# Cross-attention prologue: staging of the raw K, Q and V projection weights and the semaphores of their loads

A Trainium2 kernel in raw Bass, reviewed for correctness before it was run.

## The reference

~~~python
import numpy as np
import jax
import jax.numpy as jnp
def _softmax(x, axis=-1):
    return jax.nn.softmax(x, axis=axis)
def _gelu(x):
    return jax.nn.gelu(x, approximate=True)
def _silu(x):
    return jax.nn.silu(x)
def _sigmoid(x):
    return jax.nn.sigmoid(x)
def _layernorm(x, axis=-1, eps=1e-05):
    m = jnp.mean(x, axis=axis, keepdims=True)
    v = jnp.var(x, axis=axis, keepdims=True)
    return (x - m) / jnp.sqrt(v + eps)
def _scatter_add(tgt, idx, src, axis=0):
    return tgt.at[idx].add(src)
def _segment_sum(src, seg, n):
    return jax.ops.segment_sum(src, seg, n)
kernel_name = 'mk_decoder_preln_d1_seqx_r2_96012c'
def setup_inputs(seed: int=0):
    np.random.seed(seed)
    _w = jnp.asarray
    def _rec_inputs():
        import jax
        import jax.numpy as jnp
        _rk = jax.random.key(seed)
        x = -0.0003929 + 0.9999 * jax.random.normal(jax.random.fold_in(_rk, 1), (8, 512, 512), jnp.float32)
        _lenS = 512 - jax.random.randint(jax.random.fold_in(_rk, 7), (8,), 0, max(1, 512 // 4) + 1, jnp.int32)
        _lenS2 = 512 - jax.random.randint(jax.random.fold_in(_rk, 8), (8,), 0, max(1, 512 // 4) + 1, jnp.int32)
        _ctx_768P = jax.random.normal(jax.random.fold_in(_rk, 11), (8, 16, 384), jnp.float32)
        _ctx_768c = jax.random.dirichlet(jax.random.fold_in(_rk, 511), 0.3 * jnp.ones((16,), jnp.float32), (8, 512))
        _ctx_768t = jnp.einsum('bsk,bkd->bsd', _ctx_768c, _ctx_768P)
        _ctx_768t = _ctx_768t * jax.lax.rsqrt(jnp.mean(jnp.square(_ctx_768t)) + 1e-12) * 0.953939
        ctx_768 = 0.00095986 + 0.999812 * (_ctx_768t + 0.3 * jax.random.normal(jax.random.fold_in(_rk, 611), (8, 512, 384), jnp.float32))
        _validS = jnp.arange(512)[None, :] < _lenS[:, None]
        _validS2 = jnp.arange(512)[None, :] < _lenS2[:, None]
        _causal = jnp.tril(jnp.ones((512, 512), dtype=bool))
        mask_BxS2_bf1 = jnp.ones((8, 512), dtype=bool)
        return (x, ctx_768, mask_BxS2_bf1)
    x, ctx_768, mask_BxS2_bf1 = _rec_inputs()
    def _L0_attn_setup():
        import jax, jax.numpy as jnp
        import numpy as np
        NUM_HEADS = 16
        HIDDEN = 512
        ATTN_DIM = 64
        HEAD_OUT = 64
        OUT_DIM = 512
        BATCH, SEQ = (2, 1024)
        def _split_heads(y, h):
            b, s, _ = y.shape
            return y.reshape(b, s, h, -1).transpose(0, 2, 1, 3)
        key = jax.random.key(seed)
        ks = jax.random.split(key, 9)
        s_in = 1.0 / np.sqrt(HIDDEN)
        s_o = 1.0 / np.sqrt(NUM_HEADS * HEAD_OUT)
        return {'x': jax.random.normal(ks[0], (BATCH, SEQ, HIDDEN), dtype=jnp.float32), 'Wq': jax.random.uniform(ks[1], (HIDDEN, NUM_HEADS * ATTN_DIM), jnp.float32, -s_in, s_in), 'bq': jax.random.uniform(ks[2], (NUM_HEADS * ATTN_DIM,), jnp.float32, -s_in, s_in), 'Wk': jax.random.uniform(ks[3], (HIDDEN, NUM_HEADS * ATTN_DIM), jnp.float32, -s_in, s_in), 'bk': jax.random.uniform(ks[4], (NUM_HEADS * ATTN_DIM,), jnp.float32, -s_in, s_in), 'Wv': jax.random.uniform(ks[5], (HIDDEN, NUM_HEADS * HEAD_OUT), jnp.float32, -s_in, s_in), 'bv': jax.random.uniform(ks[6], (HIDDEN, NUM_HEADS * HEAD_OUT)[1:], jnp.float32, -s_in, s_in), 'Wo': jax.random.uniform(ks[7], (NUM_HEADS * HEAD_OUT, OUT_DIM), jnp.float32, -s_o, s_o), 'bo': jax.random.uniform(ks[8], (OUT_DIM,), jnp.float32, -s_o, s_o)}
    _L0_attn_all = _L0_attn_setup()
    _L0_attn_in = {k: v for k, v in _L0_attn_all.items() if k in ('Wq', 'bq', 'Wk', 'bk', 'Wv', 'bv', 'Wo', 'bo')}
    del _L0_attn_all
    def _L0_xattn_setup():
        import jax, jax.numpy as jnp
        import numpy as np
        DIM = 512
        CTX_DIM = 384
        HEADS = 16
        key = jax.random.key(seed)
        ks = jax.random.split(key, 7)
        B, N, M = (4, 2048, 128)
        x = jax.random.normal(ks[0], (B, N, DIM), dtype=jnp.float32)
        context = jax.random.normal(ks[1], (B, M, CTX_DIM), dtype=jnp.float32)
        context_mask = jnp.ones((B, M), dtype=bool)
        s_d = 1.0 / np.sqrt(DIM)
        s_c = 1.0 / np.sqrt(CTX_DIM)
        Wq = jax.random.normal(ks[2], (DIM, DIM), dtype=jnp.float32) * s_d
        Wk = jax.random.normal(ks[3], (CTX_DIM, DIM), dtype=jnp.float32) * s_c
        Wv = jax.random.normal(ks[4], (CTX_DIM, DIM), dtype=jnp.float32) * s_c
        Wo = jax.random.normal(ks[5], (DIM, DIM), dtype=jnp.float32) * s_d
        return {'x': x, 'context': context, 'context_mask': context_mask, 'Wq': Wq, 'Wk': Wk, 'Wv': Wv, 'Wo': Wo}
    _L0_xattn_all = _L0_xattn_setup()
    _L0_xattn_in = {k: v for k, v in _L0_xattn_all.items() if k in ('Wq', 'Wk', 'Wv', 'Wo')}
    del _L0_xattn_all
    def _L0_ffn_setup():
        import jax, jax.numpy as jnp
        import numpy as np
        BLOCK = 32
        W_BITS = 4
        ACT_BITS = 16
        def act_qdq(x):
            qmax = 2.0 ** (ACT_BITS - 1) - 1.0
            scale = jnp.maximum(jnp.max(jnp.abs(x)) / qmax, 1e-12)
            return jnp.clip(jnp.round(x / scale), -qmax - 1.0, qmax) * scale
        def fixed_qdq_u16(x):
            scale = 1.0 / 65536.0
            return jnp.clip(jnp.round(x / scale), 0.0, 65535.0) * scale
        def lpbq_dequant(w):
            O, I = w.shape
            qmax = 2.0 ** (W_BITS - 1) - 1.0
            wb = w.reshape(O, I // BLOCK, BLOCK)
            s = jnp.maximum(jnp.max(jnp.abs(wb), axis=-1, keepdims=True) / qmax, 1e-12)
            wq = jnp.clip(jnp.round(wb / s), -qmax - 1.0, qmax) * s
            return wq.reshape(O, I)
        key = jax.random.key(seed)
        k1, k2, k3, k4 = jax.random.split(key, 4)
        B, S, H, I = (2, 2048, 512, 1536)
        x = jax.random.normal(k1, (B, S, H), jnp.float32)
        w_gate = jax.random.normal(k2, (I, H), jnp.float32) * 0.02
        w_up = jax.random.normal(k3, (I, H), jnp.float32) * 0.02
        w_down = jax.random.normal(k4, (H, I), jnp.float32) * 0.02
        return {'x': x, 'w_gate': w_gate, 'w_up': w_up, 'w_down': w_down}
    _L0_ffn_all = _L0_ffn_setup()
    _L0_ffn_in = {k: v for k, v in _L0_ffn_all.items() if k in ('w_gate', 'w_up', 'w_down')}
    del _L0_ffn_all
    return {'x': x, 'ctx_768': ctx_768, 'mask_BxS2_bf1': mask_BxS2_bf1, 'L0_attn_Wq': _L0_attn_in['Wq'], 'L0_attn_bq': _L0_attn_in['bq'], 'L0_attn_Wk': _L0_attn_in['Wk'], 'L0_attn_bk': _L0_attn_in['bk'], 'L0_attn_Wv': _L0_attn_in['Wv'], 'L0_attn_bv': _L0_attn_in['bv'], 'L0_attn_Wo': _L0_attn_in['Wo'], 'L0_attn_bo': _L0_attn_in['bo'], 'L0_xattn_Wq': _L0_xattn_in['Wq'], 'L0_xattn_Wk': _L0_xattn_in['Wk'], 'L0_xattn_Wv': _L0_xattn_in['Wv'], 'L0_xattn_Wo': _L0_xattn_in['Wo'], 'L0_ffn_w_gate': _L0_ffn_in['w_gate'], 'L0_ffn_w_up': _L0_ffn_in['w_up'], 'L0_ffn_w_down': _L0_ffn_in['w_down']}
def reference(x, ctx_768, mask_BxS2_bf1, L0_attn_Wq, L0_attn_bq, L0_attn_Wk, L0_attn_bk, L0_attn_Wv, L0_attn_bv, L0_attn_Wo, L0_attn_bo, L0_xattn_Wq, L0_xattn_Wk, L0_xattn_Wv, L0_xattn_Wo, L0_ffn_w_gate, L0_ffn_w_up, L0_ffn_w_down):
    import jax
    import jax.numpy as jnp
    def _L0_attn_ref(x, Wq, bq, Wk, bk, Wv, bv, Wo, bo):
        import jax, jax.numpy as jnp
        import numpy as np
        NUM_HEADS = 16
        HIDDEN = 512
        ATTN_DIM = 64
        HEAD_OUT = 64
        OUT_DIM = 512
        BATCH, SEQ = (2, 1024)
        def _split_heads(y, h):
            b, s, _ = y.shape
            return y.reshape(b, s, h, -1).transpose(0, 2, 1, 3)
        h = NUM_HEADS
        q = _split_heads(x @ Wq + bq, h)
        k = _split_heads(x @ Wk + bk, h)
        v = _split_heads(x @ Wv + bv, h)
        scale = 1.0 / jnp.sqrt(jnp.float32(ATTN_DIM))
        pattern = jnp.einsum('bhid,bhjd->bhij', k, q) * scale
        prob = jax.nn.softmax(pattern, axis=-2)
        out = jnp.einsum('bhis,bhid->bhsd', prob, v)
        b, _, s, dv = out.shape
        concat = out.transpose(0, 2, 1, 3).reshape(b, s, h * dv)
        return concat @ Wo + bo
    def _L0_xattn_ref(x, context, context_mask, Wq, Wk, Wv, Wo):
        import jax, jax.numpy as jnp
        import numpy as np
        DIM = 512
        CTX_DIM = 384
        HEADS = 16
        B, N, _ = x.shape
        M = context.shape[1]
        hd = DIM // HEADS
        scale = hd ** (-0.5)
        q = (x @ Wq).reshape(B, N, HEADS, hd).transpose(0, 2, 1, 3)
        k = (context @ Wk).reshape(B, M, HEADS, hd).transpose(0, 2, 1, 3)
        v = (context @ Wv).reshape(B, M, HEADS, hd).transpose(0, 2, 1, 3)
        scores = jnp.einsum('bhid,bhjd->bhij', q, k) * scale
        max_neg = -jnp.finfo(scores.dtype).max
        scores = jnp.where(context_mask[:, None, None, :], scores, max_neg)
        attn = jax.nn.softmax(scores, axis=-1)
        out = jnp.einsum('bhij,bhjd->bhid', attn, v)
        out = out.transpose(0, 2, 1, 3).reshape(B, N, DIM)
        return out @ Wo
    def _L0_ffn_ref(x, w_gate, w_up, w_down):
        import jax, jax.numpy as jnp
        import numpy as np
        BLOCK = 32
        W_BITS = 4
        ACT_BITS = 16
        def act_qdq(x):
            qmax = 2.0 ** (ACT_BITS - 1) - 1.0
            scale = jnp.maximum(jnp.max(jnp.abs(x)) / qmax, 1e-12)
            return jnp.clip(jnp.round(x / scale), -qmax - 1.0, qmax) * scale
        def fixed_qdq_u16(x):
            scale = 1.0 / 65536.0
            return jnp.clip(jnp.round(x / scale), 0.0, 65535.0) * scale
        def lpbq_dequant(w):
            O, I = w.shape
            qmax = 2.0 ** (W_BITS - 1) - 1.0
            wb = w.reshape(O, I // BLOCK, BLOCK)
            s = jnp.maximum(jnp.max(jnp.abs(wb), axis=-1, keepdims=True) / qmax, 1e-12)
            wq = jnp.clip(jnp.round(wb / s), -qmax - 1.0, qmax) * s
            return wq.reshape(O, I)
        x = act_qdq(x)
        up = act_qdq(x @ lpbq_dequant(w_up).T)
        gate = act_qdq(x @ lpbq_dequant(w_gate).T)
        sig = fixed_qdq_u16(jax.nn.sigmoid(gate))
        gate = act_qdq(gate * sig)
        o = act_qdq(gate * up)
        return o @ lpbq_dequant(w_down).T
    x = x + _L0_attn_ref(_layernorm(x, axis=-1), L0_attn_Wq, L0_attn_bq, L0_attn_Wk, L0_attn_bk, L0_attn_Wv, L0_attn_bv, L0_attn_Wo, L0_attn_bo)
    x = x + _L0_xattn_ref(_layernorm(x, axis=-1), ctx_768, mask_BxS2_bf1, L0_xattn_Wq, L0_xattn_Wk, L0_xattn_Wv, L0_xattn_Wo)
    x = x + _L0_ffn_ref(_layernorm(x, axis=-1), L0_ffn_w_gate, L0_ffn_w_up, L0_ffn_w_down)
    return x
_drawn_inputs = setup_inputs
def setup_inputs(seed=0):
    import zlib
    import numpy as np
    out = dict(_drawn_inputs(seed))
    spreads = {}
    factors = {'L0_attn_Wq': 8.0,
     'L0_attn_bq': 8.0,
     'L0_attn_Wk': 8.0,
     'L0_attn_bk': 64.0,
     'L0_attn_Wv': 3.863,
     'L0_attn_bv': 3.966,
     'L0_attn_Wo': 2.849,
     'L0_attn_bo': 11.436}
    for name, (base, spread) in spreads.items():
        noise = np.random.default_rng([zlib.crc32(name.encode()), seed]).standard_normal(out[name].shape)
        drawn = base * np.exp(spread * noise) if base else spread * noise
        out[name] = jnp.asarray(drawn.astype(out[name].dtype))
    for name, factor in factors.items():
        out[name] = (out[name] * factor).astype(out[name].dtype)
    return out
~~~

## The kernel before

This version passed the check below.

Parts that the change does not touch are left out, as marked.

~~~python
from contextlib import ExitStack
import concourse.bass as bass
from concourse import mybir
F32 = mybir.dt.float32
F32R = mybir.dt.float32r
I16 = mybir.dt.int16
U16 = mybir.dt.uint16
U8 = mybir.dt.uint8
ALU = mybir.AluOpType
ACT = mybir.ActivationFunctionType
AX_X = mybir.AxisListType.X
AX_XY = mybir.AxisListType.XY
RMAX = bass.bass_isa.ReduceOp.max
P = 128
B, S, D, CD = 8, 512, 512, 384
T = B * S
DK = D // P
CK = CD // P
NT = S // P
NH = 16
HB = B // 2
HD = 64
HP = NH // 2
XD = D // NH
XG = D // P
FF = 1536
FT = FF // P
CTX_TILES = D // P
BLK = 32
EPS = 1e-5
QMAX = 32767.0
WQMAX = 7.0
ONES = 3
BIG = float(2.0 ** 100)
class Space:
# ... lines 36 to 38 left out
    def sb(self, name, shape, dt=F32):
        return self.ctx.enter_context(self.nc.sbuf_tensor(f"{self.tag}_{name}", shape, dt))
    def ps(self, name, shape, dt=F32):
        return self.ctx.enter_context(self.nc.psum_tensor(f"{self.tag}_{name}", shape, dt))
    def sem(self, name):
        self.sems.append(self.nc.alloc_semaphore(f"{self.tag}_{name}"))
# ... lines 45 to 50 left out
class Dequant:
    STEPS = 6
# ... lines 53 to 100 left out
def self_attention_stage(nc, env):
# ... lines 102 to 104 left out
    KM, QM, VM = 0, 1, 2
    SCALE = HD ** -0.5
    N = B * HP
    LAST = N - HP
    DONE = LAST // HP * NT
    U = 8
    own = (slice(0, HD), slice(HD, P))
    other = (slice(HD, P), slice(0, HD))
    TR, AV, ER = 5, 6, 3
    EMPTY = (2, 6)
    PLAN = {True: {KM: (3, 3, 3, 3), QM: (0, 0, 0, 0, 6, 6), VM: (0, 0, 0, 0, 0, 0, 6, 6)},
            False: {KM: (5, 5, 2), QM: (0, 0, 3, 5, 4), VM: (0, 0, 0, 0, 0, 6, 6)}}
    with ExitStack() as ctx:
# ... lines 118 to 240 left out
        flat = lambda tile: tile.rearrange("p k t -> p (k t)")
        tail_raw = [flat(w_raw[:, m]) for m in range(3)] + [wo_raw[:, :], xr[:, 0], xr[:, 1], on[:, 0], on[:, 1]]
        tail_low = [(xh if p < DK else xl)[:, 0, p % DK] for p in range(HP)]
        tail_high = [flat(w[:, p // 6, p % 6 // 2, p % 2]) for p in range(HP)]
# ... lines 245 to 249 left out
        tail_xol = [xol[:, 0], xol[:, 1], ol[:, 0:DK], ol[:, DK:2 * DK]]
        block = ctx.enter_context(nc.Block())
        rows = lambda j: slice(j * P, (j + 1) * P)
        def out_weights(s, t):
# ... lines 254 to 268 left out
        def _(e):
            def load_raw(n):
                if n:
                    e.wait_ge(dve_w, 3 * n)
                for m in range(3):
                    e.dma_start(w_raw[:, m], weights[m][n]).then_inc(w_in, 16)
            def load_out_weights(k):
                if k:
                    e.wait_ge(dve_wo, k)
                e.dma_start(wo_raw[:, :], env["Wo"][k * P:(k + 1) * P, :]).then_inc(wo_in, 16)
            def store_split(n):
                e.wait_ge(act_w, 3 * n + 3)
                e.wait_ge(dve_w, 3 * n + 3)
                e.dma_start(wsp[n], f32(w[:, n % 2])).then_inc(w_out[n % 2], 16)
            def load_split(n):
# ... lines 284 to 377 left out
        def _(e):
            def split_weights(n, m):
                e.wait_ge(w_in, 48 * n + 48)
                if n >= 2:
                    e.wait_ge(pe_v, n - 1)
                    e.wait_ge(w_out[n % 2], 16 * (n // 2))
                nc.scalar.activation(w[:, n % 2, m, 0], w_raw[:, m], ACT.Copy,
                                     scale=SCALE if m == QM else 1.0).then_inc(act_w, 1)
            def split_out_weights(k):
                e.wait_ge(wo_in, 16 * k + 16)
# ... lines 388 to 412 left out
            def exponent(u):
                e.wait_ge(dve_mx, u + 1)
                if u >= U:
                    e.wait_ge(pe_tr, NT * ((u - U) // NT) + NT)
                nc.scalar.activation(ex[:, u % U], st[:, u % 2], ACT.Exp, bias=nm[:, u % U:u % U + 1],
                                     accum_out=sums[:, u % U:u % U + 1]).then_inc(act_ex, 1)
            def high_exponent(v):
# ... lines 420 to 498 left out
        def _(e):
            def split_weights(n, m):
                e.wait_ge(act_w, 3 * n + m + 1)
                if m == QM:
                    nc.vector.scalar_tensor_tensor(w[:, n % 2, m, 1], w_raw[:, m], SCALE, f32(w[:, n % 2, m, 0]),
                                                   ALU.mult, ALU.subtract).then_inc(dve_w, 1)
                else:
                    nc.vector.tensor_tensor(w[:, n % 2, m, 1], w_raw[:, m], f32(w[:, n % 2, m, 0]),
                                            ALU.subtract).then_inc(dve_w, 1)
            def split_out_weights(k):
                e.wait_ge(act_wo, k + 1)
# ... lines 510 to 683 left out
        def _(e):
# ... lines 685 to 690 left out
            def divide(u):
                e.wait_ge(dve_rs, u + 1)
                nc.gpsimd.tensor_scalar(ex[:, u % U], ex[:, u % U], rs[:, u % U:u % U + 1], 1.0,
                                        ALU.mult, ALU.mult).then_inc(pool_n, 1)
            def low_heads(j):
# ... lines 696 to 735 left out
        def _(e):
# ... lines 737 to 765 left out
            def start_projection(n, m):
                if m == KM:
                    if n < HP:
                        e.wait_ge(act_w, 3 * n + KM + 1)
                        e.wait_ge(dve_w, 3 * n + KM + 1)
                    else:
                        e.wait_ge(w_back[n % 2], 16 * ((n - HP) // 2) + 16)
# ... lines 773 to 777 left out
                elif m == QM:
                    if n < HP:
                        e.wait_ge(act_w, 3 * n + QM + 1)
                        e.wait_ge(dve_w, 3 * n + QM + 1)
                    if n:
                        e.wait_ge(act_va, n)
                        e.wait_ge(dve_vb, n)
                else:
                    if n < HP:
                        e.wait_ge(act_w, 3 * n + VM + 1)
                        e.wait_ge(dve_w, 3 * n + VM + 1)
                    e.wait_ge(act_k, 2 * n + 2)
                    e.wait_ge(dve_k, 2 * n + 2)
# ... lines 791 to 811 left out
            def turn(v):
# ... lines 813 to 817 left out
                for qt in range(NT):
                    last = nc.tensor.transpose(tr[:, v % 2, rows(qt)], ex[:, (first + qt) % U, rows(kt)], ident[:, :])
                last.then_inc(pe_tr, 1)
            def product(v):
# ... lines 822 to 870 left out
            for G, s, t in slots():
# ... lines 872 to 875 left out
                if s + 1 < N:
                    plan = PLAN[out_tile(s, 0) is not None]
                    for m, done in ((KM, pe_k), (QM, pe_q), (VM, pe_v)):
                        count = plan[m][t] if t < len(plan[m]) else 0
                        if count and not any(plan[m][:t]):
                            work[m] = start_projection(s + 1, m)
                        for _ in range(count):
                            last = next(work[m])
                        if count and t == len(plan[m]) - 1:
                            last.then_inc(done, 1)
                if t < 4 and out_tile(s, 0) is not None:
# ... lines 887 to 916 left out
def mask_stage(nc, env):
    with ExitStack() as ctx:
        sp = Space(nc, ctx, "mk")
        mask_u8 = sp.sb("mask_u8", [B, S], U8)
# ... lines 921 to 924 left out
        mask_out = sp.sem("mask_out")
        block = ctx.enter_context(nc.Block())
        @block.sync
        def _(e):
# ... lines 929 to 939 left out
def cross_attention_and_feed_forward_stage(nc, env):
    ident, ident_r, mhalf = env["ident"], env["ident_r"], env["minus_half"]
    c_raw, c_sums = env["c_raw"], env["c_sums"]
    SCALE = XD ** -0.5
    HS = 4
    U = HS * NT
    N = B * XG
    LM, LA, AV = 2, 8, 4
    EX, EL, RING = 5, 4, 3
    VW = 2 * XD + 2
    SW = NH * S // P
    OT = CTX_TILES
    TILES = B * NT
    RAW, SUM, XR = 3, 3, 6
    WO_AT = (1, 2, 6, 7)
    FIRST, LAST = -9, TILES + 3
    OUT_AT, OUT_PITCH = U * (N - 2) - 6, 4
    OUT_AFTER = FIRST - (OUT_AT - U * N - LA - AV) // OUT_PITCH
    MR = 3 * XD
    STACKS = 16 * 7
    KPASS, QPASS = (3, 3, 3), (0, 0, 0, 3, 3, 3, 3)
    VPASS = ((0, 0, 0, 0, 0, 0, 0, 3, 2, 2, 2), (0, 0, 0, 0, 0, 0, 0, 0, 0, 0, 0, 0, 3, 2, 2, 2))
    ORDER = (0, 1, 2, 6, 7, 8, 9, 3, 4, 5)
    HIGH = ("act", "pool", "act", "dve", "act", "pool", "act", "act")
    LOW = ("pool", "dve", "pool", "dve", "pool", "dve", "pool", "dve")
    xsc, gsc, usc, ssc = env["x_scale"], env["gate_scale"], env["up_scale"], env["silu_scale"]
    u_weights = [env[f"w_{name}"].rearrange("(j p) h -> j p h", p=P) for name in ("gate", "up")]
    HALF = HB * S
    W2 = 2 * S
    PIECES = T // W2
    BANKS = 4
    ROUNDS = 2 * FT
    AHEAD = 3
    EVEN, SPARE = 16, 128
    osc = env["prod_scale"]
    DRING, DR = 8, 4
    TOTAL = FT * PIECES
    LOADED = TOTAL - PIECES
    HT = D // P
    EACH = TOTAL // HT
    QUADS = FT // 4
    FCHUNKS = FT * B
    w_down = env["w_down"].rearrange("(j p) i -> j p i", p=P)
    x2_rows = env["x2"].rearrange("(g n p) d -> g p n d", n=NT, p=P)
    y_rows = env["out"].rearrange("(g n p) d -> g p n d", n=NT, p=P)
    def nth(table, engine, a):
        return sum(1 for i in range(a + 1) if table[i % len(table)] == engine)
    with ExitStack() as ctx:
        sp, su, sd = (Space(nc, ctx, name) for name in ("ca", "gu", "md"))
        with ExitStack() as life:
            hold = lambda name, shape, dt=F32: life.enter_context(nc.sbuf_tensor(f"ca_{name}", shape, dt))
            ex = hold("ex", [P, EX, S])
            eh = hold("eh", [P, EL, S], F32R)
            el = hold("el", [P, EL, S], F32R)
            negm = hold("negm", [P, 2, NT, HS], F32R)
            mrow = hold("mrow", [HS, S], F32R)
            osb = hold("osb", [VW, HS, S])
            sums = hold("sums", [P, SW])
            rec = hold("rec", [P, SW])
            rec_hi = hold("rec_hi", [P, SW], F32R)
            rec_lo = hold("rec_lo", [P, SW], F32R)
            vc1 = hold("vc1", [P, NT, NH, VW], F32R)
            hold("even", [P, EVEN])
            with ExitStack() as early:
                old = lambda name, shape, dt=F32: early.enter_context(nc.sbuf_tensor(f"ca_{name}", shape, dt))
                q4 = old("q4", [P, RING, HS, S], F32R)
                k4 = old("k4", [P, RING, HS, S], F32R)
                vc0 = old("vc0", [P, NT, NH, VW], F32R)
                w_hi = old("w_hi", [P, 10, D], F32R)
                w_lo = old("w_lo", [P, 10, D], F32R)
                cr = old("cr", [P, NT, CD])
                xq = old("xq", [P, 2, DK, S], F32R)
                xc = old("xc", [P, 2, CK, S], F32R)
                maskb = old("maskb", [P, S])
                qh = old("qh", [P, S], F32R)
                ql = old("ql", [P, S], F32R)
                km = old("km", [P, S])
                kh = old("kh", [P, S], F32R)
                kl = old("kl", [P, S], F32R)
            vc = (vc0, vc1)
            with ExitStack() as later:
                new = lambda name, shape, dt=F32: later.enter_context(nc.sbuf_tensor(f"ca_{name}", shape, dt))
# ... lines 1022 to 1039 left out
            bank = lambda name, shape: life.enter_context(nc.psum_tensor(f"ca_{name}", shape, F32))
# ... lines 1041 to 1046 left out
        with ExitStack() as life:
            gate = lambda name, shape, dt=F32: life.enter_context(nc.sbuf_tensor(f"gu_{name}", shape, dt))
            gate_bank = lambda name, shape: life.enter_context(nc.psum_tensor(f"gu_{name}", shape, F32))
            u_w_raw = gate("w_raw", [P, 2, D])
            wd = gate("wd", [P, 2, D])
            u_w_hi = gate("w_hi", [P, 2, DK, P], F32R)
            u_w_lo = gate("w_lo", [P, 2, DK, P], F32R)
            deq = Dequant(nc, gate, D, dve_q)
            qi = gate("qi", [P, 2, DK, S], I16)
# ... lines 1056 to 1072 left out
        with ExitStack() as life:
            down = lambda name, shape, dt=F32: life.enter_context(nc.sbuf_tensor(f"md_{name}", shape, dt))
# ... lines 1075 to 1086 left out
            db = down("b", [P, DRING, W2])
            d_w_hi = down("w_hi", [P, FT, D], F32R)
            d_w_lo = down("w_lo", [P, FT, D], F32R)
            with ExitStack() as first_half:
                half = lambda name, shape, dt=F32: first_half.enter_context(nc.sbuf_tensor(f"md_{name}", shape, dt))
                d_w_raw = half("w_raw", [P, FF])
                d_deq = Dequant(nc, half, FF, d_dve_q)
                half("below_g", [P, 112])
# ... lines 1095 to 1099 left out
            d_acc = life.enter_context(nc.psum_tensor("md_acc", [P, 2, NT, D], F32))
        c2, c3 = c23[:, 0, 0:1], c23[:, 1, 0:1]
        u_w_in = [su.sem(f"w_in{i}") for i in range(2)]
        u_pe_tr = su.sem("pe_tr")
        act_wh = su.sem("act_wh")
        dve_wl = su.sem("dve_wl")
        u_pe_acc = su.sem("pe_acc")
        act_ev = su.sem("act_ev")
        u_dve_mx = su.sem("dve_mx")
        u_out = [su.sem(f"out{i}") for i in range(2)]
        g_in = [su.sem(f"g_in{i}") for i in range(PIECES)]
        c_done = su.sem("c_done")
        act_gq = su.sem("act_gq")
        act_sg = su.sem("act_sg")
        dve_silu = su.sem("dve_silu")
        g_out = [su.sem(f"g_out{i}") for i in range(PIECES)]
        x_scale, g_scale = ScaleSteps(nc, su, xsc), ScaleSteps(nc, su, gsc)
        ab_in = [sd.sem(f"ab_in{i}") for i in range(DRING)]
        act_q = sd.sem("act_q")
        dve_pm = sd.sem("dve_pm")
        d_w_in = sd.sem("w_in")
        d_pe_tr = sd.sem("pe_tr")
        d_act_wh = sd.sem("act_wh")
        d_dve_wl = sd.sem("dve_wl")
        act_dq = sd.sem("act_dq")
        dve_oq = sd.sem("dve_oq")
        act_oh2 = sd.sem("act_oh")
        dve_ol2 = sd.sem("dve_ol")
        pe_ck = sd.sem("pe_ck")
        xb_in = [sd.sem(f"xb_in{i}") for i in range(2)]
        dve_y = sd.sem("dve_y")
        y_out = [sd.sem(f"y_out{i}") for i in range(2)]
        s_scale, u_scale, o_scale = (ScaleSteps(nc, sd, sc) for sc in (ssc, usc, osc))
        w_in = [sp.sem(f"w_in{i}") for i in range(EX)]
        act_w = sp.sem("act_w")
        dve_w = sp.sem("dve_w")
        ones_set = sp.sem("ones_set")
        cr_in = [sp.sem(f"cr_in{i}") for i in range(NT)]
        xq_in = [sp.sem(f"xq_in{i}") for i in range(2)]
        maskb_in = sp.sem("maskb_in")
        pe_ct = sp.sem("pe_ct")
        act_ch = sp.sem("act_ch")
        dve_cl = sp.sem("dve_cl")
        pe_k = sp.sem("pe_k")
        pe_q = sp.sem("pe_q")
        pe_v = sp.sem("pe_v")
        dve_km = sp.sem("dve_km")
        act_kh = sp.sem("act_kh")
        pool_kl = sp.sem("pool_kl")
        act_qh = sp.sem("act_qh")
        dve_ql = sp.sem("dve_ql")
        act_vh = sp.sem("act_vh")
        dve_vl = sp.sem("dve_vl")
        stacked = [sp.sem(f"stacked{r}") for r in range(RING)]
        pe_mx = sp.sem("pe_mx")
        dve_mx = sp.sem("dve_mx")
        pe_mr = sp.sem("pe_mr")
        act_mr = sp.sem("act_mr")
        mr_in = [sp.sem(f"mr_in{r}") for r in range(RING)]
        pe_st = sp.sem("pe_st")
        act_ex = sp.sem("act_ex")
        high_done = {x: sp.sem(f"{x}_eh") for x in ("act", "dve", "pool")}
# ... lines 1162 to 1187 left out
        dve_am = sp.sem("dve_am")
        block = ctx.enter_context(nc.Block())
        cols = lambda i: slice(i * P, (i + 1) * P)
        xs = env["ctx"].rearrange("(n p) d -> n p d", p=P)
        def columns(tile, n):
            if CK <= n < 2 * CK:
                return tile
            return tile.rearrange("p (g j d) -> p g d j", j=HS, d=XD)
        def split_columns(tile, n):
            if CK <= n < 2 * CK:
                return tile
# ... lines 1199 to 1214 left out
        xs_out = env["x2"].rearrange("(j p) d -> j p d", p=P)
        wo = env["Wo2"].rearrange("(k p) n -> k p n", p=P)
        CHUNKS = OT * B
        is_chunk = lambda n: 0 <= n < CHUNKS
        is_tile = lambda j: 0 <= j < TILES
        acc = lambda j: pj[:, 1] if j % 2 else mx[:, 0]
        pt = lambda j: ms if j % 2 else mx[:, 1]
        rows_at = lambda tile, g: tile[:, g * S:(g + 1) * S].rearrange("h (c w) -> h c w", w=SW)
        def out_slot(G):
            i = FIRST + (G - OUT_AT) // OUT_PITCH
            return i if G >= OUT_AT and (G - OUT_AT) % OUT_PITCH == 0 and i < OUT_AFTER else None
        def batch_sums(s, t, at):
            return s // XG - 1 if t == at and s % XG == 1 and 0 < s // XG else None
        turned = d_acc[:, 1]
        tokens = lambda b: (slice(None), slice(None), slice(b * S, (b + 1) * S))
        def piece(m):
            return (m // PIECES - 1) % FT, m % PIECES
        def down_columns(j, q):
            return (slice(None), slice(4 * q, 4 * q + 4), slice(j * P, (j + 1) * P))
        def gate_at(j, n):
            return env["gate"][j, :, n * W2:(n + 1) * W2]
        @block.sync
        def _(e):
            tiles = [(env[n].rearrange("(k p) n -> k p n", p=P), k)
                     for n, kk in (("Wk2", CK), ("Wv2", CK), ("Wq2", DK)) for k in range(kk)]
            def load_weights(i):
                w, k = tiles[ORDER[i]]
                if i >= EX:
                    e.wait_ge(dve_w, i - EX + 1)
                e.dma_start(ex[:, i % EX], w[k]).then_inc(w_in[i % EX], 16)
            def load_context(j):
                if j >= NT:
                    e.wait_ge(pe_ct, j - NT + 1)
                e.dma_start(cr[:, j % NT], xs[j]).then_inc(cr_in[j % NT], 16)
            def load_x(b, part):
                if b:
                    e.wait_ge(pe_q, XG * b)
                e.dma_start(f32(xq[:, part]), env["xn2_lo" if part else "xn2_hi"][:, :, b * S:(b + 1) * S]
                            ).then_inc(xq_in[part], 16)
            def load_mask(b):
                if b:
                    e.wait_ge(dve_km, XG * b)
                e.dma_start(maskb[:, :], env["mask_f"][b:b + 1, :].partition_broadcast(P)).then_inc(maskb_in, 16)
            def stack(n, tile, src, part):
                e.dma_start(f32(tile[part * XD:(part + 1) * XD, n % RING]), f32(src[:, :])
                            ).then_inc(stacked[n % RING], 16)
            def stack_keys(n):
                r = n % RING
                if n >= RING:
                    e.wait_ge(pe_st, U * (n - RING) + U)
                e.dma_start(f32(k4[MR:MR + 1, r]), env["mask_n"][n // XG:n // XG + 1, :].partition_broadcast(HS)).then_inc(stacked[r], 16)
                e.wait_ge(act_kh, n + 1)
                stack(n, k4, kh, 0)
                stack(n, k4, kh, 1)
                e.wait_ge(pool_kl, n + 1)
                stack(n, k4, kl, 2)
            def stack_queries(n):
# ... lines 1272 to 1298 left out
            def load_out_weights(k):
# ... lines 1300 to 1303 left out
                if k >= 2:
                    e.wait_ge(dve_w, len(ORDER) + k - 1)
                e.dma_start(wo_raw[:, k % 2], wo[k]).then_inc(wo_in[k % 2], 16)
            def load_chunk(n):
# ... lines 1308 to 1446 left out
            for u in range(XR):
                e.wait_ge(x2_out[u], 16 * len(range(u, TILES, XR)))
            for r in range(ROUNDS):
                j = r - FT
# ... lines 1451 to 1482 left out
        def _(e):
# ... lines 1484 to 1505 left out
            def exponent(a):
                e.wait_ge(pe_st, a + 1)
                if a >= EX:
                    wait_low(e, a - EX)
                elif a == 0:
                    e.wait_ge(dve_w, len(ORDER))
                nc.scalar.activation(ex[:, a % EX], st[:, a % 2], ACT.Exp, scale=SCALE).then_inc(act_ex, 1)
            def high_exponent(a):
                if HIGH[a % 8] != "act":
                    return
                e.wait_ge(act_ex, a + 1)
                if a >= EL:
                    e.wait_ge(pe_av, a - EL + 1)
                nc.scalar.activation(eh[:, a % EL], ex[:, a % EX], ACT.Copy).then_inc(high_done["act"], 1)
            def out_rows(n, j):
                e.wait_ge(pe_av, U * n + NT * j + NT)
# ... lines 1522 to 1555 left out
            def out_work(i):
                if i in (24, 30):
                    u_high_weights((i - 24) // 6)
                if i - FIRST in WO_AT:
                    k = WO_AT.index(i - FIRST)
                    e.wait_ge(wo_in[k % 2], 16 * (k // 2) + 16)
                    nc.scalar.activation(wo_hi[:, k], wo_raw[:, k % 2], ACT.Copy).then_inc(act_w, 1)
                if i == OUT_AFTER + 5:
                    high_reciprocals(B - 1)
                n, j = i + 4, i - 2
                if is_tile(j):
                    e.wait_ge(pool_rs, 2 * j + 2)
                    if j >= 2:
                        e.wait_ge(pe_tr, j - 1)
                        e.wait_ge(dve_am, j - 1)
                    nc.scalar.activation(xn[:, j % 2], x2[:, j % XR], ACT.Identity, scale=rstd[:, j % 4:j % 4 + 1],
                                         bias=shift[:, j % 4:j % 4 + 1]).then_inc(act_xn, 1)
                if is_chunk(n):
                    g = n // OT
                    e.wait_ge(dve_o, n + 1)
                    if g >= 2:
                        e.wait_ge(pe_acc, NT * (g - 1))
                    nc.scalar.activation(oh[:, g % 2, n % OT], osum[:, n % SUM], ACT.Copy).then_inc(act_oh, 1)
                if is_tile(j - 1):
                    j -= 1
                    e.wait_ge(pe_tr, j + 1)
                    if j == 0:
                        e.wait_ge(pe_st, U * N)
                    nc.scalar.activation(xn3[:, :, cols(j)], pt(j).rearrange("p (k t) -> p k t", t=P),
                                         ACT.Copy).then_inc(act_xo, 1)
            for i, n in enumerate(ORDER):
                if i < NT:
                    high_context(i)
                e.wait_ge(w_in[i % EX], 16 * (i // EX) + 16)
                nc.scalar.activation(split_columns(w_hi[:, n], n), columns(ex[:, i % EX], n), ACT.Copy).then_inc(act_w, 1)
            for G, s, t in slots():
                n = s + 2
                j = emptied(t)
                if j is not None:
                    m = s if t == LA + NT + AV else s - 1
                    if 0 <= m < N:
                        out_rows(m, j)
                if t == 4 and 0 <= s < N:
                    max_row(s)
                if t == 11 and value_tile(s, 0) is not None:
                    high_value(value_tile(s, 0))
                if t == 0 and value_tile(s - 1, 1) is not None:
                    high_value(value_tile(s - 1, 1))
                if t % 2 == 0 and context_tile(s, t - 1) is not None:
                    high_context(context_tile(s, t - 1))
                a = G - LA
                if 0 <= a - 1 < U * N:
                    high_exponent(a - 1)
                if 0 <= a < U * N:
                    exponent(a)
                if t == 4 and n < N:
                    high_key(n)
                if t == 7 and n < N:
                    high_query(n)
                if batch_sums(s, t, 6) is not None:
                    high_reciprocals(batch_sums(s, t, 6))
                if out_slot(G) is not None:
# ... lines 1618 to 1689 left out
        def _(e):
# ... lines 1691 to 1716 left out
            def high_exponent(a):
# ... lines 1718 to 1720 left out
                if a >= EL:
                    e.wait_ge(pe_av, a - EL + 1)
                nc.vector.tensor_copy(eh[:, a % EL], ex[:, a % EX]).then_inc(high_done["dve"], 1)
            def low_exponent(a):
                if LOW[a % 8] != "dve":
                    return
                wait_high(e, a)
                nc.vector.tensor_tensor(el[:, a % EL], ex[:, a % EX], f32(eh[:, a % EL]),
                                        ALU.subtract).then_inc(low_done["dve"], 1)
            def reciprocals(b):
# ... lines 1731 to 1737 left out
            def u_weights_tile(r):
# ... lines 1739 to 1741 left out
                deq.tile(e, u_w_raw[:, r % 2], wd[:, r % 2], r % 2, deq.STEPS * r)
# ... lines 1743 to 1770 left out
            def out_work(i):
# ... lines 1772 to 1778 left out
                if i - FIRST - 1 in WO_AT:
                    k = WO_AT.index(i - FIRST - 1)
                    e.wait_ge(act_w, len(ORDER) + k + 1)
                    nc.vector.tensor_tensor(wo_lo[:, k], wo_raw[:, k % 2], f32(wo_hi[:, k]),
                                            ALU.subtract).then_inc(dve_w, 1)
                if i == OUT_AFTER + 4:
                    reciprocals(B - 1)
# ... lines 1786 to 1796 left out
                    nc.vector.tensor_tensor(x2[:, j % XR], acc(j), x2[:, j % XR], ALU.add).then_inc(dve_x2, 1)
                n = i + 3
                if is_chunk(n):
                    e.wait_ge(act_oh, n + 1)
                    nc.vector.tensor_tensor(ol[:, n // OT % 2, n % OT], osum[:, n % SUM],
                                            f32(oh[:, n // OT % 2, n % OT]), ALU.subtract).then_inc(dve_ol, 1)
                if is_tile(j):
                    e.wait_ge(dve_x2, j + 1)
                    nc.vector.bn_stats(stats[:, j % 2], x2[:, j % XR]).then_inc(dve_st, 1)
                if is_tile(j):
                    e.wait_ge(dve_st, 3 * j + 1)
                    nc.vector.bn_aggr(mv[:, j % 4], stats[:, j % 2]).then_inc(dve_st, 1)
                if is_tile(j - 1):
                    m = j - 1
                    e.wait_ge(act_xn, m + 1)
                    nc.vector.tensor_reduce(env["xn3_max"][:, m:m + 1], xn[:, m % 2], AX_X, ALU.max,
                                            apply_absolute_value=True).then_inc(dve_am, 1)
                if is_tile(j):
                    e.wait_ge(dve_st, 3 * j + 2)
                    nc.vector.tensor_scalar(ve[:, j % 4:j % 4 + 1], mv[:, j % 4, 1:2], EPS, None,
                                            ALU.add).then_inc(dve_st, 1)
            nc.vector.memset(f32(vc0[:, :, :, 2 * XD:VW]), 1.0).then_inc(ones_set, 1)
            nc.vector.memset(f32(vc1[:, :, :, 2 * XD:VW]), 1.0).then_inc(ones_set, 1)
            for i, n in enumerate(ORDER):
                if i < NT:
                    low_context(i)
                e.wait_ge(act_w, i + 1)
                nc.vector.tensor_tensor(split_columns(w_lo[:, n], n), columns(ex[:, i % EX], n),
                                        f32(split_columns(w_hi[:, n], n)), ALU.subtract).then_inc(dve_w, 1)
            for G, s, t in slots():
                n = s + 2
                m = G + U - LM - 1
                if 0 <= m < U * N and m % 2 == 0:
                    maxima(m)
                if t == 11 and value_tile(s, 0) is not None:
                    low_value(value_tile(s, 0))
                if t == 0 and value_tile(s - 1, 1) is not None:
                    low_value(value_tile(s - 1, 1))
                if t % 2 == 0 and context_tile(s, t - 1) is not None:
                    low_context(context_tile(s, t - 1))
                a = G - LA
                if 0 <= a - 1 < U * N:
                    high_exponent(a - 1)
                if 0 <= a - 2 < U * N:
                    low_exponent(a - 2)
                if t == 3 and n < N:
                    masked_key(n)
                if t == 8 and n < N:
                    low_query(n)
                if batch_sums(s, t, 5) is not None:
                    reciprocals(batch_sums(s, t, 5))
                if batch_sums(s, t, 8) is not None:
                    low_reciprocals(batch_sums(s, t, 8))
                if out_slot(G) is not None:
                    out_work(out_slot(G))
# ... lines 1852 to 1947 left out
        def _(e):
# ... lines 1949 to 1953 left out
            def high_exponent(a):
# ... lines 1955 to 1957 left out
                if a >= EL:
                    e.wait_ge(pe_av, a - EL + 1)
                nc.gpsimd.tensor_scalar(eh[:, a % EL], ex[:, a % EX], 1.0, 1.0, ALU.mult,
                                        ALU.mult).then_inc(high_done["pool"], 1)
            def low_exponent(a):
                if LOW[a % 8] != "pool":
                    return
                wait_high(e, a)
                nc.gpsimd.tensor_tensor(el[:, a % EL], ex[:, a % EX], f32(eh[:, a % EL]),
                                        ALU.subtract).then_inc(low_done["pool"], 1)
            def selector():
# ... lines 1969 to 2022 left out
        def _(e):
# ... lines 2024 to 2041 left out
            def key_projection(n):
# ... lines 2043 to 2045 left out
                if n == 0:
                    e.wait_ge(dve_w, CK)
                if n:
                    e.wait_ge(dve_km, n)
                for i, (w, part) in enumerate(((w_hi, 0), (w_lo, 0), (w_hi, 1))):
                    for k in range(CK):
                        yield nc.tensor.matmul(pj[:, 0], w[:, k, cols(n % XG)], xc[:, part, k],
                                               start=(i == 0 and k == 0), stop=(i == 2 and k == CK - 1))
            def query_projection(n):
                b, g = n // XG, n % XG
                if n == 0:
                    e.wait_ge(dve_w, CK + DK)
                if n:
                    e.wait_ge(dve_ql, n)
                for i, (w, part) in enumerate(((w_hi, 0), (w_lo, 0), (w_hi, 1))):
                    if g == 0 and i != 1:
                        e.wait_ge(xq_in[part], 16 * b + 16)
# ... lines 2063 to 2065 left out
            def value_projection(j):
                bank_free()
                if j == 0:
                    e.wait_ge(dve_w, len(ORDER))
                kt = j % NT
                for i, (part, w) in enumerate(((0, w_hi), (0, w_lo), (1, w_hi))):
                    for k in range(CK):
                        yield nc.tensor.matmul(ms[:, :], xc[:, part, k, cols(kt)], w[:, CK + k],
# ... lines 2074 to 2110 left out
            def out_product(i):
                g, c = i // NT, i % NT
                if i == 0:
                    e.wait_ge(dve_w, len(ORDER) + OT)
                    e.wait_ge(dve_mx, U * N)
                if i >= 2:
# ... lines 2117 to 2173 left out
            for G, s, t in slots():
# ... lines 2175 to 2182 left out
                if n < N:
# ... lines 2184 to 2187 left out
                    for name, plan, done in (("k", KPASS, pe_k), ("q", QPASS, pe_q)):
                        for _ in range(plan[t] if t < len(plan) else 0):
                            last = next(work[name])
                        if t == len(plan) - 1:
                            last.then_inc(done, 1)
                for i, plan in enumerate(VPASS):
                    if value_tile(s, i) is None or t >= len(plan) or not plan[t]:
                        continue
                    if not any(plan[:t]):
                        work["v"] = value_projection(value_tile(s, i))
                    for _ in range(plan[t]):
                        last = next(work["v"])
                    if t == len(plan) - 1:
                        last.then_inc(pe_v, 1)
                        issued["value"] += 1
# ... lines 2203 to 2245 left out
class Scale:
    def __init__(self, sp, name, columns):
        self.partial = sp.sb(f"{name}_max", [P, columns])
        self.name = name
        self.columns = columns
        self.row = sp.sb(f"{name}_row", [P, 1])
        self.all = sp.sb(f"{name}_all", [P, 1])
        self.scale = sp.sb(f"{name}_scale", [P, 1])
        self.inverse = sp.sb(f"{name}_inv", [P, 1])
def setup_stage(nc, env, ctx):
# ... lines 2256 to 2258 left out
    env["minus_half"] = mhalf = sp.sb("minus_half", [P, 8])
    for name, columns in (("x", T // P), ("gate", 2 * FT), ("up", 2 * FT), ("silu", 4 * FT), ("prod", 4 * FT)):
        env[f"{name}_scale"] = Scale(sp, name, columns)
    env["xn3_max"] = env["x_scale"].partial
    made = sp.sem("made")
    with nc.Block() as block:
        @block.gpsimd
        def _(e):
# ... lines 2267 to 2275 left out
_INS = ["x", "ctx_768", "mask_BxS2_bf1", "L0_attn_Wq", "L0_attn_bq", "L0_attn_Wk", "L0_attn_bk", "L0_attn_Wv",
        "L0_attn_bv", "L0_attn_Wo", "L0_attn_bo", "L0_xattn_Wq", "L0_xattn_Wk", "L0_xattn_Wv", "L0_xattn_Wo",
        "L0_ffn_w_gate", "L0_ffn_w_up", "L0_ffn_w_down"]
_ENV = ["x", "ctx", "mask", "Wq", "bq", "Wk", "bk", "Wv", "bv", "Wo", "bo", "Wq2", "Wk2", "Wv2", "Wo2",
        "w_gate", "w_up", "w_down"]
def decoder_layer(nc, args, out):
# ... lines 2282 to 2285 left out
    for name, shape in (("o_raw", [HP, P, T]), ("w_split", [HP, P, 3, 2, DK, P]),
# ... lines 2287 to 2291 left out
        env[name] = nc.dram_tensor(name, shape, F32, kind="Internal").ap()
    with ExitStack() as ctx:
        setup_stage(nc, env, ctx)
        mask_stage(nc, env)
        self_attention_stage(nc, env)
        cross_attention_and_feed_forward_stage(nc, env)
def kernel(**inputs):
    import numpy as _np
    import concourse.bacc as _bacc
    from concourse import mybir as _mybir
    from concourse.bass_utils import run_bass_kernel_spmd as _run
    nc = _bacc.Bacc("TRN2", target_bir_lowering=False, num_devices=1)
    arrays, args = {}, []
    for name in _INS:
# ... lines 2306 to 2309 left out
        args.append(nc.dram_tensor(f"in_{name}_dram", a.shape, _mybir.dt.from_np(a.dtype), kind="ExternalInput").ap())
    out = nc.dram_tensor("out_0_dram", (B, S, D), _mybir.dt.from_np(_np.dtype("float32")), kind="ExternalOutput").ap()
# ... lines 2312 to 2315 left out
~~~

## The change

The ten raw weight tiles of the cross-attention projections used to pass through the five slots of `ex`, so the second five loads waited for the vector engine to release a slot. The change gives every tile its own place: five in `ex` and five in a staging tensor `w_raw`, which lies over the exponent buffers `eh` and `el` that are not needed until later. The loads can then all be issued at once, and each semaphore of `w_in` counts a pair of them.

~~~diff
--- before.py
+++ after.py
@@ -988,8 +988,10 @@
         sp, su, sd = (Space(nc, ctx, name) for name in ("ca", "gu", "md"))
         with ExitStack() as life:
             hold = lambda name, shape, dt=F32: life.enter_context(nc.sbuf_tensor(f"ca_{name}", shape, dt))
             ex = hold("ex", [P, EX, S])
+            with ExitStack() as staged:
+                w_raw = staged.enter_context(nc.sbuf_tensor("ca_w_raw", [P, len(ORDER) - EX, S], F32))
             eh = hold("eh", [P, EL, S], F32R)
             el = hold("el", [P, EL, S], F32R)
             negm = hold("negm", [P, 2, NT, HS], F32R)
             mrow = hold("mrow", [HS, S], F32R)
@@ -1130,8 +1132,9 @@
         dve_y = sd.sem("dve_y")
         y_out = [sd.sem(f"y_out{i}") for i in range(2)]
         s_scale, u_scale, o_scale = (ScaleSteps(nc, sd, sc) for sc in (ssc, usc, osc))
         w_in = [sp.sem(f"w_in{i}") for i in range(EX)]
+        raw = [ex[:, i] for i in range(EX)] + [w_raw[:, i] for i in range(len(ORDER) - EX)]
         act_w = sp.sem("act_w")
         dve_w = sp.sem("dve_w")
         ones_set = sp.sem("ones_set")
         cr_in = [sp.sem(f"cr_in{i}") for i in range(NT)]
@@ -1238,11 +1241,9 @@
             tiles = [(env[n].rearrange("(k p) n -> k p n", p=P), k)
                      for n, kk in (("Wk2", CK), ("Wv2", CK), ("Wq2", DK)) for k in range(kk)]
             def load_weights(i):
                 w, k = tiles[ORDER[i]]
-                if i >= EX:
-                    e.wait_ge(dve_w, i - EX + 1)
-                e.dma_start(ex[:, i % EX], w[k]).then_inc(w_in[i % EX], 16)
+                e.dma_start(raw[i], w[k]).then_inc(w_in[i // 2], 16)
             def load_context(j):
                 if j >= NT:
                     e.wait_ge(pe_ct, j - NT + 1)
                 e.dma_start(cr[:, j % NT], xs[j]).then_inc(cr_in[j % NT], 16)
@@ -1585,10 +1586,10 @@
                                          ACT.Copy).then_inc(act_xo, 1)
             for i, n in enumerate(ORDER):
                 if i < NT:
                     high_context(i)
-                e.wait_ge(w_in[i % EX], 16 * (i // EX) + 16)
-                nc.scalar.activation(split_columns(w_hi[:, n], n), columns(ex[:, i % EX], n), ACT.Copy).then_inc(act_w, 1)
+                e.wait_ge(w_in[i // 2], 32)
+                nc.scalar.activation(split_columns(w_hi[:, n], n), columns(raw[i], n), ACT.Copy).then_inc(act_w, 1)
             for G, s, t in slots():
                 n = s + 2
                 j = emptied(t)
                 if j is not None:
@@ -1820,9 +1821,9 @@
             for i, n in enumerate(ORDER):
                 if i < NT:
                     low_context(i)
                 e.wait_ge(act_w, i + 1)
-                nc.vector.tensor_tensor(split_columns(w_lo[:, n], n), columns(ex[:, i % EX], n),
+                nc.vector.tensor_tensor(split_columns(w_lo[:, n], n), columns(raw[i], n),
                                         f32(split_columns(w_hi[:, n], n)), ALU.subtract).then_inc(dve_w, 1)
             for G, s, t in slots():
                 n = s + 2
                 m = G + U - LM - 1
~~~

## The check

The check is the build for the chip, then a run in the instruction-level simulator with its race detector on. The run must end, and the outputs must be finite and agree with the reference within bounds. The ways it can end:

A. it passes
B. a data race: two accesses to the same memory (SBUF, PSUM or DRAM) that nothing orders, a PSUM bank conflict among them
C. a semaphore race: a wait that different increments can meet, or an increment or clear that is not ordered with a wait and can change what the wait sees
D. deadlock or hang: instructions wait on each other for ever, whether the build finds the cycle, the simulator stops, or the run times out
E. NaN or inf turns up in an output or on the way
F. wrong values: finite, but they differ from the reference by more than the check allows
G. a read of memory that was never written or still holds another tile's data, or an access out of bounds
H. the build refuses the kernel: no space, an operand or instruction that the hardware rules do not allow, or a check of the builder such as low-precision accumulation
I. the chip stops the program with an error

## The review, before the run

**Place of the staging tensor.** `w_raw` is [128, 5, 512] fp32, 10 KiB per partition. It is entered in `staged` right after `ex` and released before `eh` is allocated. `eh` and `el` are 8 KiB each and follow at once, so `w_raw[:, 0..3]` lies on `eh[:, 0..3]` and `w_raw[:, 4]` on `el[:, 0]`. It is released before `eh` is allocated, so `negm`, `mrow`, `vc1` and all later addresses stay put, and it ends inside `el`. Peak space does not grow. Using a handle after its stack has closed is already done here (`w_hi`, `xq`, `k4` in `early`). The name `ca_w_raw` differs from `gu_w_raw` and `md_w_raw`.

**Reuse of that space (least trusted).** The first writes to `eh` and `el` must follow the last read of `w_raw`.
- ACT reads each raw tile for `w_hi`. DVE waits `act_w >= i + 1`, reads the same tile and increments `dve_w`. So `dve_w = 10` means that both readers have finished all ten tiles.
- ACT's `exponent(0)` holds `elif a == 0: e.wait_ge(dve_w, len(ORDER))`, which is 10, before its first `act_ex`.
- ACT's `high_exponent(0)` waits `act_ex >= 1`, so `eh[0]` is safe. Pool takes a=1 and DVE takes a=3. Their wait lines are left out, but they read `ex[:, a]` and the earlier version was race-free, so they must wait for `act_ex`.
- Pool's `low_exponent(0)` writes `el[0]`, the home of `w_raw[4]`, behind `wait_high(e, a)`. That wait is behind `act_ex`.

Every overlapping write is therefore ordered through `dve_w`, `act_ex` and, for `el`, `high_done`. PE reads `eh` and `el` only after these writes.

**`ex` itself.** Slots 0 to 4 are now loaded once, so the removed `dve_w` wait guarded a reuse that no longer exists. The first exponent into slot 0 waits for all ten subtractions, and slots 1 to 4 follow in ACT order.

**Load semaphores.** `i // 2` for i = 0..9 gives 0..4, which matches the five semaphores in `w_in`. Each receives 2 × 16 = 32, and every wait is for 32, the full total. No partial sum from two DMAs in flight can satisfy it; the Trainium skill's DMA page warns of intermediate counts on a shared semaphore, and none is used here. The final value was also 32 before, so any later wait or clear sees the same number.

**Deadlock.** Tile i = 0 now also needs load 1, i = 2 needs load 3, and i = 6 needs load 7. A hang would need sync to block between the two loads of a pair on something behind that ACT wait.
- `load_x(0)`, `load_mask(0)` and `load_context(0..3)` do not wait.
- `stack_keys(0)` needs `high_key(0)`, which ACT reaches only after its whole weight loop. The old version would have hung if any weight load came behind it.

The unseen call order is a small residual risk.

**Lost transitive ordering.** Sync no longer sees `dve_w >= 5` early. Most visible later loads carry their own waits (among them `act_kh`, `pool_kl`, `pe_st`, `pe_q`, `dve_km`, `pe_ct`, or `dve_w` from `len(ORDER) + k - 1`). PE consumes `w_lo` only after `dve_w`, so its completion implies those reads.

**Start of the block.** The DMA now writes the `eh`/`el` area at once. The previous stage's block has ended, and its DRAM outputs are loaded here without a semaphore for b = 0, so its stores must already be complete.

**Shapes and numerics.** `raw[i]` is [128, 512], as was `ex[:, i % EX]`, and `columns` rearranges it identically. Loads, ACT and DVE all index `raw[i]` with the same i. All values are written before they are read, and the arithmetic is unchanged.

Chances: A 89%, B 4%, C 1%, D 2%, E 0.5%, F 1%, G 1%, H 1%, I 0.5%.

Forecast: A

## The result

The version passed the check. It also gave the right result on a Trainium2 chip.

## An earlier try

An earlier version of this change failed with a semaphore race:

~~~text
SemaphoreRace: SP (I-23490) increments semaphore 167:ca_w_in0 from 16 to 32 and is not ordered after Activation (I-25752)'s wait for it >= 16, which can be met by SP (I-23480) (incremented it to 16) and also by this update: on hardware the wait may pass after either.
~~~

From that version to this one:

~~~diff
--- before.py
+++ after.py
@@ -1236,19 +1236,19 @@
             return (slice(None), slice(4 * q, 4 * q + 4), slice(j * P, (j + 1) * P))
         def gate_at(j, n):
             return env["gate"][j, :, n * W2:(n + 1) * W2]
         @block.sync
         def _(e):
             tiles = [(env[n].rearrange("(k p) n -> k p n", p=P), k)
                      for n, kk in (("Wk2", CK), ("Wv2", CK), ("Wq2", DK)) for k in range(kk)]
             def load_weights(i):
                 w, k = tiles[ORDER[i]]
-                e.dma_start(raw[i], w[k]).then_inc(w_in[i % EX], 16)
+                e.dma_start(raw[i], w[k]).then_inc(w_in[i // 2], 16)
             def load_context(j):
                 if j >= NT:
                     e.wait_ge(pe_ct, j - NT + 1)
                 e.dma_start(cr[:, j % NT], xs[j]).then_inc(cr_in[j % NT], 16)
             def load_x(b, part):
                 if b:
                     e.wait_ge(pe_q, XG * b)
                 e.dma_start(f32(xq[:, part]), env["xn2_lo" if part else "xn2_hi"][:, :, b * S:(b + 1) * S]
                             ).then_inc(xq_in[part], 16)
@@ -1581,19 +1581,19 @@
                     j -= 1
                     e.wait_ge(pe_tr, j + 1)
                     if j == 0:
                         e.wait_ge(pe_st, U * N)
                     nc.scalar.activation(xn3[:, :, cols(j)], pt(j).rearrange("p (k t) -> p k t", t=P),
                                          ACT.Copy).then_inc(act_xo, 1)
             for i, n in enumerate(ORDER):
                 if i < NT:
                     high_context(i)
-                e.wait_ge(w_in[i % EX], 16 * (i // EX) + 16)
+                e.wait_ge(w_in[i // 2], 32)
                 nc.scalar.activation(split_columns(w_hi[:, n], n), columns(raw[i], n), ACT.Copy).then_inc(act_w, 1)
             for G, s, t in slots():
                 n = s + 2
                 j = emptied(t)
                 if j is not None:
                     m = s if t == LA + NT + AV else s - 1
                     if 0 <= m < N:
                         out_rows(m, j)
                 if t == 4 and 0 <= s < N:
~~~

## Which parts matter

Each of these was run through the same check:

- the change without its part at lines 1242 to 1244 (from `if i >= EX:`) of the kernel before: deadlocked ("DeadlockException: Deadlock detected! / simulate(): machine quiescent with 30 timeline(s) still parked — deadlock: /   core 0 I-23491: parked on SemWait { wait: SyncWait { sync_type: semaphore, id: 173, ant_name: Some("ca_dve_w"), wait_mode: sem_ge_imm, wait_value: Some(1), wait_reg: None }, receive_overhead_ns: 0 }")
- the change without its part at lines 1589 to 1590 (from `e.wait_ge(w_in[i % EX], 16 * (i // EX) + 16)`) of the kernel before: failed with a semaphore race ("SemaphoreRace: Activation (I-25752) waits for semaphore $167 ca_w_in0 >= 16, which can be met by SP (I-23480) (incremented it to 16) and also by SP (I-23481) (incremented it to 32): on hardware the wait may pass after either.")

## Why

**The semaphore count.** The change issues all ten raw loads without waiting, so two loads that share a semaphore can be in flight together. `then_inc(w_in[i // 2], 16)` sends loads 0 and 1 to `w_in[0]`, loads 2 and 3 to `w_in[1]`, and so on up to loads 8 and 9 on `w_in[4]`. Each semaphore receives exactly 32. `e.wait_ge(w_in[i // 2], 32)` asks for that full total, so both increments are needed to meet it and no other increment can come.

Three runs decide this point.

- The earlier try kept `w_in[i % EX]` and the wait `16 * (i // EX) + 16`. Loads 0 and 5 share `w_in[0]`, and ACT's first trip waits for 16. Either load can supply that 16, so the wait does not prove that tile 0 has landed. The tool reported that "on hardware the wait may pass after either".
- With the new loads and the old ACT lines, loads 0 and 1 both feed `w_in[0]`, and ACT again waits for 16. The same kind of race appears.
- With the old loads and the new ACT wait, the kernel deadlocks. Sync issues loads 0 to 4, which leaves each semaphore at 16. Before load 5 it stops at `e.wait_ge(dve_w, i - EX + 1)`, that is, `dve_w >= 1`. ACT stands in its first weight trip, before its activation, waiting for `w_in[0] >= 32`, and the second 16 is load 5's. DVE's first subtraction waits for `act_w >= 1`, which that activation would give. The tool shows the sync end: parked on `ca_dve_w` with value 1.

**What the removed wait did.** In the kernel before, `e.wait_ge(dve_w, i - EX + 1)` protected the slot of `ex`. It also held load 5's increment of `w_in[0]` until ACT had passed its wait for 16, through `act_w` and then `dve_w`. Giving every tile its own memory removed the first need only. The full-total wait replaces the second.

**The overlaid memory.** `w_raw` takes 10 KiB per partition directly after `ex`, and its stack closes before `eh` and `el`, 8 KiB each, are allocated. Tiles 5 to 8 therefore lie on `eh` and tile 9 on `el[:, 0]`. The last readers of the raw tiles are ACT's copy and DVE's subtraction. DVE's `dve_w` reaches 10 only after both have read all ten tiles. ACT's `exponent(0)` holds `e.wait_ge(dve_w, len(ORDER))`, which is 10, before it writes. `high_exponent` on ACT waits for `act_ex`, and Pool's `low_exponent` waits through `wait_high(e, a)`. The race detector accepted this order. A smaller count in the `exponent(0)` wait would leave the last tiles outside that wait; whether other waits would still order them was not run.

**`ex` as staging.** Slots 0 to 4 are loaded once. Their first rewrite is by `exponent`, behind the same wait for 10.

**Progress.** ACT's first trip now needs loads 0 and 1 both issued. The call order on sync is in lines left out, but the passing run shows that no cycle arises there.

**Not settled.** No run removed the `staged` allocation alone or altered the `exponent(0)` wait. Whether `w_in[i % EX]` with every wait raised to 32 would also pass was not run. No timing is shown, so the gain from early loads is unknown.

## On a chip

The race reports show each load raising its semaphore in one step of 16, while the DMA page of the Trainium skill says that up to 16 engines finish independently, so on a chip two loads sharing a semaphore can mix their increments. A wait for the full 32 is indifferent to that mixing, and the chip run gave the right result.

## The review in hindsight

The review forecast a pass and was right. The deciding step was "Each receives 2 × 16 = 32, and every wait is for 32, the full total", and the wait for the full total is a difference both from the earlier try and from the run with the old ACT lines (those lines also read tiles 5 to 9 from `ex`).

The overlay was also traced properly: the byte sizes place tiles 5 to 8 on `eh` and tile 9 on `el[:, 0]`, and the chain through `dve_w`, `act_ex` and `high_done` was followed to the first writers.

One sentence is incomplete: "the removed `dve_w` wait guarded a reuse that no longer exists." That wait also kept the second increment of each `w_in` semaphore behind ACT's wait for the first. The earlier try failed on that second duty. The conclusion survives because the review counted the semaphores separately.

Naming the overlay as least trusted was reasonable, but the runs shown put the sensitive place at the pairing of loads and waits.

## What to carry to other kernels

When a wait is removed because a buffer is no longer reused, check what else it ordered: here it also kept a later increment of a shared semaphore behind an earlier wait. If several DMAs in flight share one semaphore, check that no wait on it can be met by a part of them or by another load's increments; a semaphore for each is the other way. Change the increments and the waits together, since each half of this change alone failed, one with a deadlock and one with a semaphore race.
